# Graph attention: gathered keys and values, summed messages, residual and normalisation

A Trainium2 kernel in Tile, and a series of changes to it. Each change is traced through the code, then its result is given.

The kernel first builds a key/value table `kv_tab` in DRAM, then walks 101 groups of 2048 edges, each split into quads of 512; the main loop covers groups 0 to 99 and a tail finishes group 100. GpSimd gathers sender rows into 16 `kv` slots, TensorE and ScalarE compute the edge networks, and VectorE forms scores and messages. TensorE then sums the messages with one-hot matrices into a window of 128 receiver rows per group and carries the previous window into the next. Most windows wait in the list `ready` to be normalised, then in `written`, and leave by DMA to `out`, where consecutive windows overlap. `manual_schedule` fixes each engine's program order, tracked dependencies, `add_manual_dep` and a `wait_ge` for the rows of `load_rows` supply the waits, and an `Else` block recomputes `out` from `kv_tab` and the inputs when `general` is not 0.

## The inputs

The reference program's inputs, by name, type and shape:

~~~text
x: float32 [6250, 128]
src: int32 [206250]
dst: int32 [206250]
edge_attr_32: float32 [206250, 32]
edge_attr_32_n2: float32 [206250, 32]
edge_weight: float32 [206250]
L0_gnn_rad_W1: float32 [32, 128]
L0_gnn_rad_b1: float32 [128]
L0_gnn_rad_W2: float32 [128, 128]
L0_gnn_rad_b2: float32 [128]
L0_gnn_sph_W1: float32 [32, 128]
L0_gnn_sph_b1: float32 [128]
L0_gnn_sph_W2: float32 [128, 128]
L0_gnn_sph_b2: float32 [128]
L0_gnn_Wq: float32 [128, 128]
L0_gnn_Wk: float32 [128, 128]
L0_gnn_Wv: float32 [128, 128]
~~~

## The kernel

This version passes the check below.

~~~python
import math
from contextlib import ExitStack
import numpy as np
import concourse.bass as bass
import concourse.tile as tile
from concourse import mybir
from concourse.bass import ds
from concourse.masks import make_identity
from concourse._compat import with_exitstack
F32 = mybir.dt.float32
BF16 = mybir.dt.bfloat16
U8 = mybir.dt.uint8
I32 = mybir.dt.int32
AF = mybir.ActivationFunctionType
OP = mybir.AluOpType
AX = mybir.AxisListType
PSUM = bass.MemoryType.PSUM
DRAM = bass.MemoryType.DRAM
SP = mybir.EngineType.SP
ACT = mybir.EngineType.Activation
WAIT = mybir.DependencyInfo(mybir.DependencyClass.Sync, mybir.DependencyReason.DATA)
P = 128
N = 6250
D = 128
HEADS = 8
HD = D // HEADS
R = 32
E = 206250
GT = 16
QT = 4
NQ = GT // QT
NG = math.ceil(E / (P * GT))
NT = NG * GT
EG = P * GT
EQ = P * QT
QUADS = math.ceil(E / EQ)
NB = math.ceil(N / P)
NBC = 7
ROWS = (NB + 1) * P
W = 32
LB = 4
ROW_BYTES = 2 * D * 4
XQ = 10
RING = 16
ROW_TILES = 52
ROW_FIRST = 20
ROW_LAST = 392
ROW_LEAD = 8
ROW_UNIT = 32
ROW_ACT = 64
XU = 4
WRITE_LAG = 3
READY_LAG = 2
MAGIC = float(0x5f3759df)
ROW_SEMS = 8
CHECK = 20
XL = 3
NEIGHBORS = 16.0
EPS = 1e-5
SCALE = 1.0 / (math.sqrt(HD) * NEIGHBORS)
@with_exitstack
def gnn_kernel(ctx, tc, x, src, dst, weight, edges, rad_W1, rad_b1, rad_W2, rad_b2,
               sph_W1, sph_b1, sph_W2, sph_b2, Wq, Wk, Wv, out):
    nc = tc.nc
    const = ctx.enter_context(tc.tile_pool(name="const", bufs=1))
    dram = ctx.enter_context(tc.tile_pool(name="dram", bufs=1, space=DRAM))
    kv_tab = dram.tile([NB * P, 2 * D], F32, name="kv_tab")
    rel_lin = dram.tile([NT, P], BF16, name="rel_lin")
    acc = dram.tile([ROWS, D], F32, name="acc")
    wkv = const.tile([P, 2 * D], F32, name="wkv")
    wq = const.tile([P, D], F32, name="wq")
    dst_i = const.tile([P, NT], I32, name="dst_i")
    src_i = const.tile([P, NT], I32, name="src_i")
    src_x = const.tile([P, math.ceil(XQ / NQ) * GT], I32, name="src_x")
    at_i = const.tile([ROW_TILES, P], I32, name="at_i")
    scale = const.tile([P, NT], F32, name="scale")
    w1 = const.tile([P, D], F32, name="w1")
    w2 = const.tile([P, 2, D], F32, name="w2")
    b1 = const.tile([P, 2], F32, name="b1")
    b2 = const.tile([P, 2], F32, name="b2")
    bsum = const.tile([P, 1], F32, name="bsum")
    brow = const.tile([3, QT, D], BF16, name="brow")
    onesb = const.tile([3, P], BF16, name="onesb")
    ident = const.tile([P, P], F32, name="ident")
    col = const.tile([P, P], F32, name="col")
    row = const.tile([P, 1], F32, name="row")
    roww = const.tile([P, 1], F32, name="roww")
    ones = const.tile([P, P], F32, name="ones")
    eps = const.tile([P, 1], F32, name="eps")
    rel = const.tile([P, NT], F32, name="rel")
    gb_i = const.tile([1, NG], I32, name="gb_i")
    off = const.tile([P, NG, NQ], F32, name="off")
    rowq = const.tile([P, NG], F32, name="rowq")
    rowp = const.tile([P, NG], F32, name="rowp")
    gb = const.tile([P, NG], F32, name="gb")
    step = const.tile([P, NG - 1], F32, name="step")
    ends = const.tile([P, 8], F32, name="ends")
    general = const.tile([1, 1], I32, name="general")
    gp = ctx.enter_context(tc.tile_pool(name="group", bufs=2))
    ep = ctx.enter_context(tc.tile_pool(name="edge", bufs=2))
    aux = ctx.enter_context(tc.tile_pool(name="aux", bufs=1, space=PSUM))
    side = aux.tile([P, QT * P], F32, name="side")
    colp, rowwp = side[:, :P], side[:, P:P + 1]
    alphas = side[:, 2 * P:2 * P + QT * HEADS].rearrange("p (t h) -> p t h", h=HEADS)
    def quad_of(name, bufs, width=D):
        return ep.tile([P, QT, width], F32, name=name, bufs=bufs)
    def gather(o, table, index):
        return nc.gpsimd.indirect_dma_start(
            out=o, out_offset=None, in_=table,
            in_offset=bass.IndirectOffsetOnAxis(ap=index, axis=0))
    order = [g * NQ + j for g in range(NG) for j in (0, 2, 1, 3) if g * NQ + j < QUADS]
    row_at = [ROW_FIRST + (n + 1) * (ROW_LAST - ROW_FIRST) // ROW_TILES for n in range(ROW_TILES)]
    row_quads = {order[i] for i in row_at}
    row_of = {}
    row_done = {}
    rows_left = {SP: [], ACT: []}
    row_sems = [tc.alloc_semaphore(f"rows_{n}") for n in range(ROW_SEMS)]
    row_count = [0] * ROW_SEMS
    def next_rows(engine, n):
        left = rows_left[engine]
        while n > 0 and left:
            row = next(left[0], None)
            if row is None:
                left.pop(0)
                continue
            row()
            n -= 1
    r_of = {}
    feats_of, relb_of, act_of, kv_of, hot_of, hotT_of, x_of, q_of, msg_of = ({} for _ in range(9))
    po_of, part_of, to_of, tot_of, xT_of, y0_of, kq_of, pick_of, pq_of, pw_of = ({} for _ in range(10))
    def gathers(q, marks=()):
        kv = quad_of("kv", RING, 2 * D)
        for t in range(QT - 1 if q in row_quads else QT):
            o = gather(kv[:, t, :], kv_tab, src_i[:, q * QT + t:q * QT + t + 1])
            if marks:
                tc.add_manual_dep(o.ins, marks[t].ins.name, WAIT, reason="no gather ahead of TensorE")
        kv_of[q] = kv
    def load_rows(i):
        k = next((k for k in range(ROW_TILES) if i <= row_at[k] - ROW_LEAD), None)
        start = None if k is None else (row_at[k - 1] if k else ROW_FIRST) - ROW_LEAD + 1
        if k is None or i < start:
            return
        q = order[row_at[k]]
        slots = row_at[k] - ROW_LEAD + 1 - start
        table = kv_tab.bitcast(U8).rearrange("(o n) b -> o (n b)", o=1)
        def rows_by(engine, name, a, b):
            for e in range(a, b, ROW_UNIT):
                m = min(ROW_UNIT, b - e)
                rows = nc.values_load_multi_w_load_instructions(
                    at_i[k:k + 1, e:e + m], engines=(name,), min_val=0,
                    max_val=(N - 1) * ROW_BYTES,
                    skip_runtime_bounds_check_because="senders are nodes")[1]
                for p, r in zip(range(e, e + m), rows):
                    yield lambda p=p, r=r: signalled(engine.dma_start(
                        row_of[q][p:p + 1, 0, :].bitcast(U8), table[:, ds(r, ROW_BYTES)]))
        def signalled(o):
            tc.no_tile_sem_insts.add(o.ins.name)
            tc.add_to_no_dep_group(f"rows_{q}", o.ins)
            o.then_inc(row_sems[k % ROW_SEMS], 16)
            row_count[k % ROW_SEMS] += 16
            row_done[q] = row_sems[k % ROW_SEMS], row_count[k % ROW_SEMS]
        n = P - ROW_ACT
        if i == start:
            row_of[q] = quad_of("wide", 3, P)[:, :2, :].rearrange("p t d -> p (t d)")[:, None, :]
            rows_left[SP].append(rows_by(nc.sync, SP, 0, n))
            rows_left[ACT].append(rows_by(nc.scalar, ACT, n, P))
        for engine, m in ((SP, n), (ACT, ROW_ACT)):
            a, b = (math.ceil(m * j / slots) for j in (i - start, i - start + 1))
            next_rows(engine, b - a)
    def kv_parts(q, t):
        if q not in row_quads:
            return [(t, kv_of[q][:, t, :])]
        return [(slice(0, QT - 1), kv_of[q][:, :QT - 1, :]), (slice(QT - 1, QT), row_of[q])]
    def load_feats(g, mark=None):
        feats_of[g] = gp.tile([P, EG // 2], F32, name="feats", bufs=3)
        o = nc.sync.dma_start(feats_of[g], edges[g])
        if mark is not None:
            tc.add_manual_dep(o.ins, mark.ins.name, WAIT, reason="one signal of TensorE a quad")
    def quads_in(g):
        return min(NQ, QUADS - g * NQ)
    def load_rel(g, pool, bufs):
        relb_of[g] = pool.tile([P, EQ], BF16, name="relb", bufs=bufs)
        r = rel_lin[g * GT:(g + 1) * GT, :].rearrange("(j t) e -> j (t e)", j=NQ)
        nc.sync.dma_start(relb_of[g], r[:, None, :].to_broadcast([NQ, W, EQ]))
    made = []
    def pick(g):
        n = quads_in(g)
        pick_of[g] = gp.tile([P, NQ, W], F32, name="pick")
        nc.vector.tensor_tensor(
            pick_of[g][:, :n, :], colp[:, None, :W].to_broadcast([P, n, W]),
            off[:, g, :n, None].to_broadcast([P, n, W]), op=OP.is_equal)
    def turn_q(g, pt):
        n = quads_in(g)
        o = nc.tensor.matmul(pt[:, :n * W], x_of[g], pick_of[g][:, :n, :], start=True, stop=True)
        for m in made:
            tc.declare_no_dep(o.ins, m.ins, reason="VectorE has read it")
        xT_of[g] = gp.tile([P, P], F32, name="xT")
        return lambda: nc.scalar.activation(xT_of[g][:, :n * W], pt[:, :n * W], AF.Copy)
    def make_q(g, pt):
        n = quads_in(g) * W
        nc.tensor.matmul(pt[:n, :D], xT_of[g][:, :n], wq, start=True, stop=True)
        q_of[g] = gp.tile([P, D], F32, name="q")
        return lambda: nc.scalar.activation(q_of[g][:n, :], pt[:n, :D], AF.Copy)
    def one_hots_T(g):
        hotT_of[g] = gp.tile([P, EQ], F32, name="hotT")
        nc.vector.tensor_tensor(hotT_of[g], relb_of[g], rowwp.to_broadcast([P, EQ]),
                                op=OP.is_equal)
    def one_hots(g):
        hot_of[g] = gp.tile([P, GT, W], F32, name="hot", bufs=3)
        nc.vector.tensor_tensor(
            hot_of[g], rel[:, g * GT:(g + 1) * GT, None].to_broadcast([P, GT, W]),
            colp[:, None, :W].to_broadcast([P, GT, W]), op=OP.is_equal)
    def rows_from(table, at):
        return table.bitcast(U8).rearrange("n b -> (n b)")[ds(at, P * D * 4)].rearrange(
            "(p b) -> p b", p=P)
    def load_x(g, mark=None):
        if g not in r_of:
            n = min(XU, NG - g)
            rows = nc.values_load_multi_w_load_instructions(
                gb_i[:1, g:g + n], engines=(SP,), min_val=0, max_val=(N - P) * D * 4,
                skip_runtime_bounds_check_because="the table is clamped to it")[1]
            r_of.update(zip(range(g, g + n), rows))
        x_of[g] = gp.tile([P, D], F32, name="x", bufs=XL + 4)
        o = nc.sync.dma_start(x_of[g].bitcast(U8), rows_from(x, r_of[g]))
        if mark is not None:
            tc.add_manual_dep(o.ins, mark.ins.name, WAIT, reason="one signal of TensorE a quad")
    manual = ctx.enter_context(ExitStack())
    manual.enter_context(tc.manual_schedule())
    nc.sync.dma_start(src_x, src[:, :math.ceil(XQ / NQ) * GT])
    nc.scalar.dma_start(wkv[:, :D], Wk)
    nc.scalar.dma_start(wkv[:, D:], Wv)
    nc.scalar.dma_start(wq, Wq)
    make_identity(nc, ident)
    nc.gpsimd.iota(col, pattern=[[1, P]], base=0, channel_multiplier=0,
                   allow_small_or_imprecise_dtypes=True)
    nc.gpsimd.iota(row, pattern=[[1, 1]], base=0, channel_multiplier=1,
                   allow_small_or_imprecise_dtypes=True)
    nc.vector.memset(ones, 1.0)
    nc.vector.memset(eps, EPS)
    lit = const.tile([P, 1], F32, name="lit")
    nc.scalar.activation(lit, eps, AF.Silu)
    nc.vector.memset(ends, 0.0)
    nc.vector.memset(onesb, 1.0)
    with tc.tile_pool(name="nodes", bufs=1) as nodes, \
            tc.tile_pool(name="nodes_ps", bufs=2, space=PSUM) as nps:
        chunks = [(c, min(QT, NB - c)) for c in range(0, NB, QT)]
        quads_x = order[:XQ]
        xs_of = {}
        smalls = []
        for i, (w, b, bb) in enumerate(((rad_W2, rad_b1, rad_b2), (sph_W2, sph_b1, sph_b2))):
            smalls += [(w2[:, i, :], w), (b1[:, i:i + 1], b[:, None]), (b2[:, i:i + 1], bb[:, None])]
        for i, w in enumerate((rad_W1, sph_W1, rad_W1, sph_W1)):
            smalls.append((w1[i * R:(i + 1) * R, :], w))
        def load_nodes(k):
            c, n = chunks[k]
            xs = ep.tile([P, EQ], F32, name="act", bufs=8).rearrange("p (t d) -> p t d", d=D)
            xs_of[k] = xs
            full = min(n, N // P - c)
            if full > 0:
                nc.sync.dma_start(xs[:, :full, :],
                                  x[c * P:(c + full) * P, :].rearrange("(p n) d -> p n d", p=P))
            if full < n:
                nc.vector.memset(xs[:, full, :], 0.0)
                nc.sync.dma_start(xs[:N - (c + full) * P, full, :], x[(c + full) * P:, :])
        def gather_x(q):
            xs_of[q, "x"] = xs = quad_of("msg", XQ)
            for t in range(QT):
                gather(xs[:, t, :], x, src_x[:, q * QT + t:q * QT + t + 1])
        def turn(k, n):
            pt = nps.tile([P, QT, P], F32, name="pt", bufs=3)
            for i in range(n):
                nc.tensor.transpose(pt[:, i, :], xs_of[k][:, i, :], ident)
            xT_of[k] = nodes.tile([P, QT, P], F32, name="xT", bufs=4)
            nc.scalar.activation(xT_of[k][:, :n, :], pt[:, :n, :], AF.Copy)
        def k_and_v(k, n):
            kvs = quad_of("kv", RING, 2 * D)
            for h in range(0, n, 2):
                m = min(2, n - h)
                pk = nps.tile([P, 2, 2 * D], F32, name="pk", bufs=3)
                for i in range(m):
                    nc.tensor.matmul(pk[:, i, :], xT_of[k][:, h + i, :], wkv, start=True, stop=True)
                nc.vector.tensor_copy(kvs[:, h:h + m, :], pk[:, :m, :])
            return kvs
        def store(k, kvs):
            c, n = chunks[k]
            nc.sync.dma_start(kv_tab[c * P:(c + n) * P, :].rearrange("(p n) d -> p n d", p=P),
                              kvs[:, :n, :])
        qb = nodes.tile([P, NG, NQ], F32, name="qb")
        relT = nodes.tile([P, math.ceil(NT / P), P], BF16, name="relT")
        df = rel[:1, :NG * NQ]
        b_in = nodes.tile([3, 2, D], F32, name="b_in")
        b_left = nodes.tile([3, D], F32, name="b_left")
        b_part = nodes.tile([3, D], BF16, name="b_part")
        b_all = nodes.tile([3, D], F32, name="b_all")
        b_row = nodes.tile([3, 3], F32, name="b_row")
        for i, b in enumerate((rad_b2, sph_b2)):
            smalls.append((b_in[:, i, :], b[None, :].to_broadcast([3, D])))
        def bias_rows():
            nc.vector.tensor_tensor(b_left, b_in[:, 0, :], b_in[:, 1, :], op=OP.add)
            for i in range(3):
                nc.vector.tensor_copy(b_part, b_left)
                nc.vector.tensor_scalar(b_row[:, i:i + 1], row[:3], float(i), None, op0=OP.is_equal)
                if i == 0:
                    nc.vector.tensor_scalar(b_all, b_part, b_row[:, 0:1], None, op0=OP.mult)
                else:
                    nc.vector.scalar_tensor_tensor(b_all, b_part, b_row[:, i:i + 1], b_all,
                                                   op0=OP.mult, op1=OP.add)
                if i < 2:
                    nc.vector.tensor_tensor(b_left, b_left, b_part, op=OP.subtract)
            nc.vector.tensor_copy(brow, b_all[:, None, :].to_broadcast([3, QT, D]))
        rows_f = nodes.tile([P, ROW_TILES], F32, name="rows_f")
        def row_bytes():
            for k, i in enumerate(row_at):
                c = order[i] * QT + QT - 1
                nc.vector.tensor_scalar(rows_f[:, k:k + 1], src_i[:, c:c + 1],
                                        float(ROW_BYTES), None, op0=OP.mult)
        def turn_rows():
            pt = nps.tile([P, QT, P], F32, name="pt", bufs=3)
            nc.tensor.transpose(pt[:ROW_TILES, 0, :], rows_f, ident)
            nc.vector.tensor_copy(at_i, pt[:ROW_TILES, 0, :])
        def firsts():
            nc.vector.tensor_copy(df, dst_i[:1, ::QT])
        def starts():
            pq = nps.tile([P, NG * NQ], F32, name="pb", bufs=1)
            nc.tensor.matmul(pq, ones[:1, :], df, start=True, stop=True)
            nc.vector.tensor_scalar(qb.rearrange("p g j -> p (g j)"), pq, float(N - W), 0.0,
                                    op0=OP.min, op1=OP.max)
        def receivers(part):
            g = slice(part * NG // 4, (part + 1) * NG // 4)
            t = slice(g.start * GT, g.stop * GT)
            relv = rel[:, t].rearrange("p (g j t) -> p g j t", j=NQ, t=QT)
            nc.vector.tensor_copy(rel[:, t], dst_i[:, t])
            nc.vector.tensor_tensor(
                relv, relv, qb[:, g, :, None].to_broadcast([P, g.stop - g.start, NQ, QT]),
                op=OP.subtract)
        def tables():
            nc.vector.tensor_scalar(gb, qb[:, :, 0], float(N - P), None, op0=OP.min)
            nc.vector.tensor_scalar(gb_i, gb[:1], float(D * 4), None, op0=OP.mult)
            load_x(0)
            for j in range(NQ):
                b = slice(j * W, (j + 1) * W)
                nc.vector.tensor_scalar(roww[b, :], row[b, :], float(j * W), None, op0=OP.subtract)
                nc.vector.tensor_tensor(rowq[b], qb[b, :, j], gb[b], op=OP.subtract)
            nc.vector.tensor_scalar(rowq, rowq, roww, None, op0=OP.add)
            nc.vector.tensor_tensor(off, gb[:, :, None].to_broadcast([P, NG, NQ]), qb, op=OP.subtract)
            nc.vector.tensor_scalar(off, off, row, None, op0=OP.add)
            nc.vector.tensor_copy(rowwp, roww)
            nc.vector.tensor_copy(colp, col)
        def steps():
            nc.vector.tensor_tensor(step, gb[:, 1:], gb[:, :NG - 1], op=OP.subtract)
            nc.vector.tensor_scalar(rowp[:, 1:], step, -1.0, row, op0=OP.mult, op1=OP.add)
            nc.vector.memset(rowp[:, :1], -1.0)
        def turn_rel(t):
            n = min(P, NT - t)
            pt = nps.tile([P, QT, P], F32, name="pt", bufs=3)
            nc.tensor.transpose(pt[:n, 0, :], rel[:, t:t + n], ident)
            nc.scalar.activation(relT[:n, t // P, :], pt[:n, 0, :], AF.Copy)
        def store_rel(a, b):
            for i, n in ((slice(a, min(b, NT // P)), P), (slice(NT // P, b), NT % P)):
                if i.start < i.stop:
                    t = slice(i.start * P, i.start * P + (i.stop - i.start) * n)
                    nc.sync.dma_start(rel_lin[t, :].rearrange("(n p) e -> p n e", p=n), relT[:n, i, :])
        def first_rel():
            turn_rel(0)
            store_rel(0, 1)
        AHEAD = RING - 2
        beside = {3: [firsts], 4: [starts], 5: [lambda: receivers(0)], 6: [tables],
                  7: [first_rel], 11: [steps]}
        q0 = []
        def first_q(f):
            q0.append(nps.tile([P, NG * NQ], F32, name="pb", bufs=1)[:, :P])
            f(0, q0[-1])()
        n = len(chunks)
        beside.update({n + 1: [lambda: pick(0)], n + 2: [lambda: first_q(turn_q), lambda: one_hots_T(0)],
                       n + 3: [lambda: one_hots(0)], n + 4: [lambda: first_q(make_q)], n + 5: [bias_rows],
                       n + 6: [row_bytes], n + 7: [turn_rows]})
        for part in range(1, 4):
            beside.setdefault(7 + part, []).append(lambda part=part: receivers(part))
        for q in quads_x:
            gather_x(q)
        warm = nps.tile([P, NG * NQ], F32, name="pb", bufs=1)
        for _ in range(12):
            nc.tensor.transpose(warm[:, :P], ident, ident)
        for k in range(8):
            load_nodes(k)
            if k == 5:
                nc.sync.dma_start(dst_i, dst)
        work = [(k, n) for k, (c, n) in enumerate(chunks)] + [((q, "x"), QT) for q in quads_x]
        turn(*work[0])
        turn(*work[1])
        for i, (k, n) in enumerate(work):
            if i + 2 < len(work):
                turn(*work[i + 2])
            kvs = k_and_v(k, n)
            for o, w in smalls[i:i + 1]:
                nc.scalar.dma_start(o, w)
            if i >= len(chunks):
                kv_of[k[0]] = kvs
                a = (i - len(chunks)) * 5 // 4
                for t in range(a * P + P, min(((i - len(chunks) + 1) * 5 // 4 + 1) * P, NT), P):
                    turn_rel(t)
                for f in beside.get(i, []):
                    f()
                continue
            store(k, kvs)
            if k + 8 < len(chunks):
                load_nodes(k + 8)
            if k == 4:
                nc.sync.dma_start(src_i, src)
            for f in beside.get(k, []):
                f()
            if i == len(chunks) - 1:
                load_rel(0, gp, 1)
                load_feats(0)
                nc.sync.dma_start(scale, weight)
        for q in order[XQ:AHEAD]:
            gathers(q)
        nc.vector.tensor_tensor(bsum, b2[:, 0:1], b2[:, 1:2], op=OP.add)
        store_rel(1, math.ceil(NT / P))
        nc.vector.tensor_scalar(scale, scale, SCALE, None, op0=OP.mult)
    with tc.tile_pool(name="ps", bufs=1, space=PSUM) as pp, tc.tile_pool(name="loop", bufs=1) as lp:
        def hidden_of(q, i):
            g, j = divmod(q, NQ)
            r0, c0 = 2 * R * (j // 2) + i * R, EQ * (j % 2)
            act_of[q, i] = pp.tile([P, EQ], F32, name="ph", bufs=2)
            return nc.tensor.matmul(act_of[q, i], w1[r0:r0 + R, :],
                                    feats_of[g][r0:r0 + R, c0:c0 + EQ], start=True, stop=True)
        def q_at_edges(q):
            g, j = divmod(q, NQ)
            b = slice(j * W, (j + 1) * W)
            pq_of[q] = pp.tile([P, EQ], F32, name="pq", bufs=2).rearrange("p (t d) -> p t d", d=D)
            made.clear()
            for t in range(QT):
                o = nc.tensor.matmul(pq_of[q][:, t, :], hotT_of[g][b, t * P:(t + 1) * P],
                                     q_of[g][b, :], start=True, stop=True)
                made.append(o)
            return o
        def after(o, mark, reason="one signal of TensorE a quad"):
            tc.add_manual_dep(o.ins, mark.ins.name, WAIT, reason=reason)
        def behind(o, marks, k):
            if marks:
                after(o, marks[k], "a signal of TensorE behind the quad's own")
        def first_layers(q):
            return [hidden_of(q, i) for i in range(2)][-1]
        def silus(q, mark, marks=(), between=None):
            for i in range(2):
                act = ep.tile([P, EQ], F32, name="act", bufs=8)
                o = nc.scalar.activation(act, act_of[q, i], AF.Silu, bias=b1[:, i:i + 1])
                if i == 0:
                    after(o, mark)
                else:
                    behind(o, marks, 0)
                act_of[q, i] = act
                if i == 0 and between:
                    between()
        def weigh(q):
            pw = pp.tile([P, EQ], F32, name="pw", bufs=2)
            nc.tensor.matmul(pw, onesb, brow.rearrange("p t d -> p (t d)"), start=True, stop=False)
            pw = pw_of[q] = pw.rearrange("p (t d) -> p t d", d=D)
            marks = []
            for t in range(QT):
                for i in range(2):
                    o = nc.tensor.matmul(pw[:, t, :], act_of[q, i][:, t * P:(t + 1) * P], w2[:, i, :],
                                         start=False, stop=(t == QT - 1 and i == 1))
                    marks.append(o)
            return marks
        def multiply(q, mark=None, t=slice(0, QT)):
            if t.start == 0:
                kq_of[q] = quad_of("kq", 3)
            if t.start == 0 and q in row_done:
                o = nc.vector.wait_ge(*row_done[q])
                tc.declare_fence(o.ins, group=f"rows_{q}")
            for u, kv in kv_parts(q, t):
                o = nc.vector.tensor_tensor(kq_of[q][:, u, :], pq_of[q][:, u, :], kv[:, :, :D],
                                            op=OP.mult)
                if mark is not None:
                    after(o, mark)
        def scores(q, t=slice(0, QT), marks=(), weighted=True):
            n = t.stop - t.start
            m = kq_of[q][:, t, :]
            nc.vector.tensor_tensor(m, pw_of[q][:, t, :], m, op=OP.mult)
            alpha = alphas[:, t, :]
            o = nc.vector.tensor_reduce(alpha, m.rearrange("p t (h e) -> p t h e", e=HD), AX.X, OP.add)
            behind(o, marks, 1)
            if not weighted:
                return alpha
            o = nc.vector.tensor_tensor(
                alpha, alpha,
                scale[:, q * QT + t.start:q * QT + t.stop, None].to_broadcast([P, n, HEADS]),
                op=OP.mult)
            behind(o, marks, 2)
            return alpha
        def messages(q, alpha, t=slice(0, QT), marks=()):
            if t.start == 0:
                msg_of[q] = quad_of("msg", XQ)
            for u, kv in kv_parts(q, t):
                n = u.stop - u.start
                o = nc.vector.tensor_tensor(
                    msg_of[q][:, u, :].rearrange("p t (h e) -> p t h e", e=HD),
                    kv[:, :, D:].rearrange("p t (h e) -> p t h e", e=HD),
                    alpha[:, u.start - t.start:u.stop - t.start, :, None].to_broadcast(
                        [P, n, HEADS, HD]), op=OP.mult)
                behind(o, marks, 3)
        def sum_quads(g, t, j=None):
            if g not in po_of:
                po_of[g] = pp.tile([P, D], F32, name="po")
            for j in range(NQ) if j is None else (j,):
                o = nc.tensor.matmul(po_of[g][j * W:(j + 1) * W, :], hot_of[g][:, j * QT + t, :],
                                     msg_of[g * NQ + j][:, t, :], start=(t == 0), stop=(t == QT - 1))
            return o
        def wide_one_hots(q):
            t = slice(q * QT, (q + 1) * QT)
            d = gp.tile([P, QT], F32, name="d", bufs=NQ)
            nc.vector.tensor_copy(d, dst_i[:, t])
            nc.vector.tensor_scalar(d, d, gb[:, q // NQ:q // NQ + 1], None, op0=OP.subtract)
            hot_of[q, "wide"] = quad_of("wide", 3, P)
            nc.vector.tensor_tensor(hot_of[q, "wide"], d[:, :, None].to_broadcast([P, QT, P]),
                                    colp[:, None, :].to_broadcast([P, QT, P]), op=OP.is_equal)
        def weigh_wide(q):
            for t in range(QT):
                hot = hot_of[q, "wide"][:, t, :]
                nc.scalar.activation(hot, hot, AF.Identity, scale=scale[:, q * QT + t:q * QT + t + 1],
                                     bias=ends[:, 7:8])
        def sum_wide(q, t, start=False, stop=False):
            nc.tensor.matmul(po_of[q // NQ], hot_of[q, "wide"][:, t, :], msg_of[q][:, t, :],
                             start=start, stop=stop)
        def place(g):
            to = to_of[g] = gp.tile([P, 2, P], F32, name="to" if g < NG - 2 else f"to_{NG - g}",
                                    bufs=2 if g < NG - 2 else 1)
            if g < NG - 1:
                nc.vector.tensor_scalar(to[:, 0, :], colp, rowq[:, g:g + 1], None, op0=OP.is_equal)
            nc.vector.tensor_scalar(to[:, 1, :], colp, rowp[:, g:g + 1], None, op0=OP.is_equal)
        def part_sums(g):
            n = quads_in(g) * W
            part_of[g] = gp.tile([P, D], F32, name="part")
            nc.scalar.activation(part_of[g][:n, :], po_of[g][:n, :], AF.Copy)
        def sum_group(g):
            n, part, to = quads_in(g) * W, part_of[g], to_of[g]
            ph = pp.tile([P, EQ], F32, name="pq", bufs=2)
            nc.tensor.matmul(ph[:, :D], to[:n, 0, :], part[:n, :], start=True, stop=(g == 0))
            if g:
                nc.tensor.matmul(ph[:, :D], to[:, 1, :], tot_of[g - 1], start=False, stop=True)
            tot_of[g] = gp.tile([P, D], F32, name="tot")
            return lambda: nc.scalar.activation(tot_of[g], ph[:, :D], AF.Copy)
        def first_of(g):
            return max(g - (g - (NG - LB)) % LB, 0)
        def moments(g, total, adder=nc.vector, added=False):
            first = first_of(g)
            if g == first:
                y0_of[g] = (gp.tile([P, LB, D], F32, name="y0"), gp.tile([P, LB, 2], F32, name="mv"))
            y0, mv = y0_of[first]
            k = g - first
            if not added:
                adder.tensor_tensor(y0[:, k, :], total, x_of[g], op=OP.add)
            st = gp.tile([P, 6], F32, name="st")
            nc.vector.bn_stats(st, total if added else y0[:, k, :])
            nc.vector.bn_aggr(mv[:, k, :], st)
        def roots(a, b):
            first = first_of(a)
            sd = gp.tile([P, LB], F32, name="sd")
            nc.scalar.activation(sd[:, :b - a], y0_of[first][1][:, a - first:b - first, 1], AF.Sqrt,
                                 bias=eps)
            return sd
        def shifts(a, b, rs):
            first, n = first_of(a), b - a
            shift = gp.tile([P, LB], F32, name="shift")
            nc.vector.scalar_tensor_tensor(shift[:, :n], y0_of[first][1][:, a - first:b - first, 0],
                                           -1.0, rs[:, :n], op0=OP.mult, op1=OP.mult)
            return shift
        def scaled(g, rs, shift, slot):
            y = y0_of[first_of(g)][0][:, g - first_of(g), :]
            nc.scalar.activation(y, y, AF.Identity, scale=rs, bias=shift)
            written.append((g, y, slot))
        def normalize(a, b, sd):
            rs = gp.tile([P, LB], F32, name="rs")
            nc.vector.reciprocal(rs[:, :b - a], sd[:, :b - a])
            shift = shifts(a, b, rs)
            for g in range(a, b):
                scaled(g, rs[:, g - a:g - a + 1], shift[:, g - a:g - a + 1], 0)
        def inverse_roots(a, b):
            n = b - a
            v = gp.tile([P, LB], F32, name="v")[:, :n]
            nc.vector.tensor_scalar(v, y0_of[a][1][:, :n, 1], EPS, None, op0=OP.add)
            rs = gp.tile([P, LB], F32, name="rs")
            r = rs[:, :n]
            nc.vector.tensor_scalar(r.bitcast(I32), v.bitcast(I32), -0.5, MAGIC, op0=OP.mult, op1=OP.add)
            h = gp.tile([P, LB], F32, name="h")[:, :n]
            for _ in range(3):
                nc.vector.tensor_tensor(h, r, r, op=OP.mult)
                nc.vector.scalar_tensor_tensor(h, h, -0.5, v, op0=OP.mult, op1=OP.mult)
                nc.vector.scalar_tensor_tensor(r, h, 1.5, r, op0=OP.add, op1=OP.mult)
            shift = shifts(a, b, rs)
            for g in range(a, b):
                ready.append((g, rs[:, g - a:g - a + 1], shift[:, g - a:g - a + 1]))
            ready_at.append((b + 1) * NQ + NQ - 1 + READY_LAG)
        def statistics(g):
            moments(g, tot_of[g])
            if g < NG - LB and first_of(g + 1) > g:
                inverse_roots(first_of(g), g + 1)
        def write_rows(n=1, slot=None):
            for _ in range(min(n, len(written))):
                if slot is not None and slot < written[0][2] + WRITE_LAG:
                    return
                g, y, _ = written.pop(0)
                nc.sync.dma_start(rows_from(out, r_of.pop(g)), y.bitcast(U8))
        def outside(o, values, low, high):
            lo = gp.tile([values.shape[0], 2], F32, name="lo", bufs=2)
            nc.vector.tensor_reduce(lo[:, 0:1], values, AX.X, OP.min)
            nc.vector.tensor_reduce(lo[:, 1:2], values, AX.X, OP.max)
            nc.vector.tensor_scalar(lo[:, 0:1], lo[:, 0:1], float(low), None, op0=OP.is_lt)
            nc.vector.scalar_tensor_tensor(o, lo[:, 1:2], float(high), lo[:, 0:1],
                                           op0=OP.is_gt, op1=OP.add)
        checks = [lambda: outside(ends[:, 0:1], rel, 0, W - 1),
                  lambda: outside(ends[:, 1:2], rowq, 0, P - 1),
                  lambda: outside(ends[:, 2:3], step, 0, P),
                  lambda: outside(ends[:, 3:4], gb[:, :1], 0, 0),
                  lambda: outside(ends[:, 4:5], gb[:, NG - 1:], N - P, N - P)]
        def verdict():
            pe = pp.tile([P, D], F32, name="po")
            nc.tensor.matmul(pe[:1, :8], ones[:, :1], ends, start=True, stop=True)
            found = gp.tile([1, 1], F32, name="found")
            nc.vector.tensor_reduce(found, pe[:1, :8], AX.X, OP.add)
            nc.vector.tensor_scalar(general, found, 0.0, None, op0=OP.is_gt)
        written, ready, ready_at = [], [], []
        load_feats(1)
        load_rel(1, lp, 4)
        load_feats(2)
        load_rel(2, lp, 4)
        for g in range(1, XL):
            load_x(g)
        silus(order[0], first_layers(order[0]))
        pick(1)
        q_at_edges(order[0])
        silus(order[1], first_layers(order[1]))
        multiply(order[0])
        marks = weigh(order[0])
        mark = marks[-1]
        for g in range(NG - 1):
            for slot, j in enumerate((0, 2, 1, 3)):
                q = g * NQ + j
                i = g * NQ + slot
                turned, past, old = None, mark, marks
                if slot == 0 and g == CHECK + len(checks) + 1:
                    verdict()
                if slot == 0:
                    turned = turn_q(g + 1, pp.tile([P, EQ], F32, name="pq", bufs=2))
                if slot == 1 and 2 <= g:
                    turned = sum_group(g - 2)
                if slot == 2:
                    turned = make_q(g + 1, pp.tile([P, EQ], F32, name="pq", bufs=2))
                if 1 <= g:
                    for t in ((), (0, 1), (2,), (3,))[slot]:
                        mark = sum_quads(g - 1, t)
                first_layers(order[i + 2])
                mark = q_at_edges(order[i + 1])
                marks = weigh(order[i + 1])
                def copies():
                    if turned:
                        turned()
                    if 1 <= g and slot == 3:
                        part_sums(g - 1)
                silus(order[i + 2], mark, marks, copies)
                if ready and ready_at[-1] <= i:
                    scaled(*ready.pop(0), i)
                if i + AHEAD < len(order):
                    gathers(order[i + AHEAD], old[-QT:])
                multiply(order[i + 1], mark)
                messages(q, scores(q, marks=marks), marks=marks)
                if slot == 0:
                    if g + XL < NG:
                        load_x(g + XL, past)
                if slot == 2:
                    if g + 3 < NG:
                        load_feats(g + 3, past)
                if slot == 3 and g + 3 < NG:
                    load_rel(g + 3, lp, 4)
                if slot == 0 and 1 <= g:
                    one_hots(g)
                if slot == 1:
                    one_hots_T(g + 1)
                    if g + 2 < NG:
                        pick(g + 2)
                if slot == 2 and 1 <= g:
                    place(g - 1)
                write_rows(1, i)
                if slot == (3 if g < NG - 2 else 2):
                    if 2 <= g:
                        statistics(g - 2)
                if slot == 3:
                    if CHECK <= g < CHECK + len(checks):
                        checks[g - CHECK]()
                if g == NG - 3 and slot in (0, 2):
                    wide_one_hots(order[slot // 2 - 3])
                if g == NG - 2 and slot == 0:
                    wide_one_hots(order[-1])
                    n = nc.values_load(general, min_val=0, max_val=1)
                    place(g)
                    place(NG - 1)
                if g == NG - 3 and slot in (1, 3):
                    weigh_wide(order[slot // 2 - 3])
                if g == NG - 2 and slot == 1:
                    weigh_wide(order[-1])
                load_rows(i)
        g, (a, b, c) = NG - 1, order[-3:]
        halves = (slice(0, QT // 2), slice(QT // 2, QT))
        first_layers(c)
        mark = q_at_edges(b)
        marks = weigh(b)
        turned = sum_group(g - 2)
        for t in range(QT):
            sum_quads(g - 1, t)
        silus(c, mark, marks)
        while ready:
            scaled(*ready.pop(0), 0)
        sd = roots(g - 3, g - 2)
        turned()
        part_sums(g - 1)
        messages(a, scores(a, weighted=False))
        multiply(b, mark)
        normalize(g - 3, g - 2, sd)
        write_rows(len(written))
        mark = q_at_edges(c)
        turned = sum_group(g - 1)
        marks = weigh(c)
        turned()
        po_of[g] = pp.tile([P, EQ], F32, name="ph", bufs=2)[:, :D]
        nc.tensor.matmul(po_of[g], ident, x_of[g], start=True, stop=False)
        for t in range(QT):
            sum_wide(a, t)
        nc.tensor.matmul(po_of[g], to_of[g][:, 1, :], tot_of[g - 1], start=False, stop=False)
        messages(b, scores(b, weighted=False))
        for t in range(QT):
            sum_wide(b, t)
        moments(g - 2, tot_of[g - 2], nc.gpsimd)
        multiply(c, mark)
        moments(g - 1, tot_of[g - 1], nc.gpsimd)
        sd = roots(g - 2, g)
        normalize(g - 2, g, sd)
        write_rows(len(written))
        alpha = scores(c, weighted=False)
        for h in halves:
            messages(c, alpha[:, h], h)
            for t in range(h.start, h.stop):
                sum_wide(c, t, stop=(t == QT - 1))
        moments(g, po_of[g], added=True)
        sd = roots(g, g + 1)
        rs = gp.tile([P, LB], F32, name="rs")
        nc.vector.reciprocal(rs[:, 0:1], sd[:, 0:1])
        ys, mv = y0_of[first_of(g)]
        y = ys[:, LB - 1, :]
        assert not written and not ready
        nc.vector.tensor_scalar(y, po_of[g], mv[:, LB - 1, 0:1], rs[:, 0:1], op0=OP.subtract, op1=OP.mult)
        nc.sync.dma_start(out[N - P:, :], y)
    manual.close()
    def scatter_add(index, values):
        nc.gpsimd.indirect_dma_start(out=acc, out_offset=bass.IndirectOffsetOnAxis(ap=index, axis=0),
                                     in_=values, in_offset=None, compute_op=OP.add)
    def general_group(g):
        with tc.tile_pool(name="lg", bufs=1) as lg, tc.tile_pool(name="lb", bufs=1) as lb, \
                tc.tile_pool(name="lps", bufs=1, space=PSUM) as pp:
            feats = lg.tile([P, EG // 2], F32, name="feats_l")
            nc.sync.dma_start(feats, edges[ds(g, 1)].rearrange("o p e -> (o p) e"))
            cols = ds(g * GT, GT)
            src_g = lg.tile([P, GT], I32, name="src_g")
            nc.vector.tensor_copy(src_g, src_i[:, cols])
            dst_g = lg.tile([P, GT], I32, name="dst_g")
            nc.vector.tensor_copy(dst_g, dst_i[:, cols])
            dstf_g = lg.tile([P, GT], F32, name="dstf_g")
            nc.vector.tensor_copy(dstf_g, dst_g)
            scale_g = lg.tile([P, GT], F32, name="scale_g")
            nc.vector.tensor_copy(scale_g, scale[:, cols])
            for j in range(NQ):
                kv = lb.tile([P, QT, 2 * D], F32, name="kv_l")
                qe = lb.tile([P, QT, D], F32, name="qe_l")
                xe = lb.tile([P, QT, D], F32, name="xe_l")
                for t in range(j * QT, (j + 1) * QT):
                    gather(kv[:, t % QT, :], kv_tab, src_g[:, t:t + 1])
                    gather(xe[:, t % QT, :], x, dst_g[:, t:t + 1])
                px = pp.tile([P, QT, P], F32, name="px_l")
                for t in range(QT):
                    nc.tensor.transpose(px[:, t, :], xe[:, t, :], ident)
                nc.vector.tensor_copy(xe, px)
                pq = pp.tile([P, QT, D], F32, name="pq_l")
                for t in range(QT):
                    nc.tensor.matmul(pq[:, t, :], xe[:, t, :], wq, start=True, stop=True)
                nc.vector.tensor_copy(qe, pq)
                r0, c0 = 2 * R * (j // 2), EQ * (j % 2)
                act = lb.tile([P, 2, EQ], F32, name="act_l")
                for i in range(2):
                    ph = pp.tile([P, EQ], F32, name="ph_l")
                    r = slice(r0 + i * R, r0 + (i + 1) * R)
                    nc.tensor.matmul(ph, w1[r, :], feats[r, c0:c0 + EQ], start=True, stop=True)
                    nc.scalar.activation(act[:, i, :], ph, AF.Silu, bias=b1[:, i:i + 1])
                pt = pp.tile([P, EQ], F32, name="pt_l")
                for i in range(2):
                    nc.tensor.matmul(pt, w2[:, i, :], act[:, i, :], start=(i == 0), stop=(i == 1))
                wt = act[:, 0, :]
                nc.vector.tensor_scalar(wt, pt, bsum, None, op0=OP.add)
                pw = pp.tile([P, QT, D], F32, name="pw_l")
                for t in range(QT):
                    nc.tensor.transpose(pw[:, t, :], wt[:, t * P:(t + 1) * P], ident)
                m = qe
                nc.vector.tensor_tensor(m, qe, kv[:, :, :D], op=OP.mult)
                nc.vector.tensor_tensor(m, m, pw, op=OP.mult)
                alpha = lb.tile([P, QT, HEADS], F32, name="alpha_l")
                nc.vector.tensor_reduce(alpha, m.rearrange("p t (h e) -> p t h e", e=HD), AX.X, OP.add)
                nc.vector.tensor_tensor(
                    alpha, alpha,
                    scale_g[:, j * QT:(j + 1) * QT, None].to_broadcast([P, QT, HEADS]), op=OP.mult)
                msg = xe
                nc.vector.tensor_tensor(
                    msg.rearrange("p t (h e) -> p t h e", e=HD),
                    kv[:, :, D:].rearrange("p t (h e) -> p t h e", e=HD),
                    alpha[:, :, :, None].to_broadcast([P, QT, HEADS, HD]), op=OP.mult)
                for t in range(QT):
                    d = dstf_g[:, j * QT + t:j * QT + t + 1]
                    pd = pp.tile([P, P], F32, name="pd")
                    nc.tensor.transpose(pd, d.to_broadcast([P, P]), ident)
                    same = lb.tile([P, P], F32, name="same")
                    nc.vector.tensor_scalar(same, pd, d, None, op0=OP.is_equal)
                    earlier = lb.tile([P, P], F32, name="earlier")
                    nc.vector.tensor_tensor(earlier, same, before, op=OP.mult)
                    to = lb.tile([P, 4], F32, name="to")
                    nc.vector.tensor_reduce(to[:, 0:1], earlier, AX.X, OP.max)
                    nc.vector.tensor_tensor(to[:, 1:2], spare, d, op=OP.subtract)
                    nc.vector.tensor_tensor(to[:, 2:3], to[:, 1:2], to[:, 0:1], op=OP.mult)
                    to_i = lb.tile([P, 1], I32, name="to_i")
                    nc.vector.tensor_tensor(to_i, to[:, 2:3], d, op=OP.add)
                    ps = pp.tile([P, D], F32, name="ps_l")
                    nc.tensor.matmul(ps, same, msg[:, t, :], start=True, stop=True)
                    part = lb.tile([P, D], F32, name="part_l")
                    nc.scalar.activation(part, ps, AF.Copy)
                    scatter_add(to_i, part)
    def general_rows(r):
        with tc.tile_pool(name="ln", bufs=1) as lp:
            a = lp.tile([P, D], F32, name="a")
            nc.sync.dma_start(a, acc[ds(r, P), :])
            st = lp.tile([P, 6], F32, name="st_l")
            nc.vector.bn_stats(st, a)
            mv = lp.tile([P, 2], F32, name="mv_l")
            nc.vector.bn_aggr(mv, st)
            sd = lp.tile([P, 1], F32, name="sd_l")
            nc.scalar.activation(sd, mv[:, 1:2], AF.Sqrt, bias=eps)
            rs = lp.tile([P, 1], F32, name="rs_l")
            nc.vector.reciprocal(rs, sd)
            y = lp.tile([P, D], F32, name="y_l")
            nc.vector.tensor_scalar(y, a, mv[:, 0:1], rs, op0=OP.subtract, op1=OP.mult)
            nc.sync.dma_start(out[ds(r, P), :], y)
    with tc.If(n == 0, preferred_fallthrough_block=False) as held:
        pass
    with held.Else():
        before = const.tile([P, P], F32, name="before")
        nc.vector.tensor_scalar(before, col, row, None, op0=OP.is_lt)
        spare = const.tile([P, 1], F32, name="spare")
        nc.vector.tensor_scalar(spare, row, float(NB * P), None, op0=OP.add)
        nc.sync.dma_start(acc[:N, :], x)
        with tc.For_i(0, NG, 1) as g:
            general_group(g)
        with tc.For_i(0, N - P, P) as r:
            general_rows(r)
        general_rows(N - P)
_WEIGHTS = ["rad_W1", "rad_b1", "rad_W2", "rad_b2", "sph_W1", "sph_b1", "sph_W2", "sph_b2",
            "Wq", "Wk", "Wv"]
def _columns(v, mode):
    return np.pad(np.asarray(v), (0, NT * P - E), mode=mode).reshape(NT, P).T
def _features(*both):
    halves = [np.pad(np.asarray(v), ((0, NT * P - E), (0, 0))).reshape(NG, 2, EG // 2, R)
              for v in both]
    return np.stack(halves, axis=2).transpose(0, 1, 2, 4, 3).reshape(NG, P, EG // 2)
def kernel(**inputs):
    import concourse.bacc as bacc
    from concourse.bass_utils import run_bass_kernel_spmd
    given = {
        "x": inputs["x"],
        "src": _columns(inputs["src"], "edge"),
        "dst": _columns(inputs["dst"], "edge"),
        "weight": _columns(inputs["edge_weight"], "constant"),
        "edges": _features(inputs["edge_attr_32"], inputs["edge_attr_32_n2"]),
        **{w: inputs["L0_gnn_" + w] for w in _WEIGHTS},
    }
    nc = bacc.Bacc("TRN2", target_bir_lowering=False, num_devices=1)
    arrays, args = {}, []
    for name, v in given.items():
        v = np.ascontiguousarray(v)
        arrays[f"in_{name}"] = v
        args.append(nc.dram_tensor(f"in_{name}", v.shape, mybir.dt.from_np(v.dtype),
                                   kind="ExternalInput").ap())
    out = nc.dram_tensor("out_0", (N, D), F32, kind="ExternalOutput").ap()
    with tile.TileContext(nc) as tc:
        gnn_kernel(tc, *args, out)
    return run_bass_kernel_spmd(nc, [arrays], core_ids=[0]).results[0]["out_0"]
~~~

## The check

Each version is built for the chip and then run in the instruction-level simulator with its race detector on. The run must end, and the outputs must be finite and agree with the reference within bounds. A version can fail by a data race (a PSUM bank conflict among them), a semaphore race, a deadlock, NaN or inf, wrong values, a read of memory that it has not written, or a refusal by the build. The simulator fills memory that was never written with NaN and refuses most reads of bytes that still belong to an earlier tile. Tile gives a tile its slot at its first write; tiles of one tag take their slots in the order in which the code first writes them, while other ready work may be reordered; a deadlock over slots is found when the kernel is built.

## Change 1, to the kernel above

~~~diff
--- before.py
+++ after.py
@@ -718,7 +718,7 @@
         messages(a, scores(a, weighted=False))
         multiply(b, mark)
         normalize(g - 3, g - 2, sd)
-        write_rows(len(written))
+        write_rows()
         mark = q_at_edges(c)
         turned = sum_group(g - 1)
         marks = weigh(c)
@@ -736,7 +736,7 @@
         moments(g - 1, tot_of[g - 1], nc.gpsimd)
         sd = roots(g - 2, g)
         normalize(g - 2, g, sd)
-        write_rows(len(written))
+        write_rows(2)
         alpha = scores(c, weighted=False)
         for h in halves:
             messages(c, alpha[:, h], h)
@@ -748,7 +748,6 @@
         nc.vector.reciprocal(rs[:, 0:1], sd[:, 0:1])
         ys, mv = y0_of[first_of(g)]
         y = ys[:, LB - 1, :]
-        assert not written and not ready
         nc.vector.tensor_scalar(y, po_of[g], mv[:, LB - 1, 0:1], rs[:, 0:1], op0=OP.subtract, op1=OP.mult)
         nc.sync.dma_start(out[N - P:, :], y)
     manual.close()
~~~

The change makes the first `write_rows` call after the main loop issue one write, makes the second issue two, and removes the assertion that `written` and `ready` are empty. Two things are to be checked: whether those calls together issue a write for every group still in `written`, and whether writes to overlapping rows of `out` land in group order, ahead of the last DMA to `out[N - P:, :]`.

`statistics(96)` runs at `g` = 98, slot 3, which is `i` = 395, and puts groups 93 to 96 in `ready` with a `ready_at` of 397. `scaled` takes 93, 94 and 95 at `i` = 397, 398 and 399, and `while ready:` takes 96. `WRITE_LAG` holds group 93 until `i` = 400, but the loop ends at 399. With 97 from `normalize(g - 3, g - 2, sd)`, `written` holds five groups. `write_rows()` pops 93, the next `normalize` appends 98 and 99, and `write_rows(2)` pops 94 and 95. Groups 96 to 99 stay in the list.

`written.pop(0)` keeps group order, and the tracked write-after-write on `out` puts the issued DMAs ahead of `out[N - P:, :]`, which begins at row 6122. At the average of E / N = 33 edges per receiver, group 95 starts near row 5896 and its 128 rows end near 6024. No DMA covers the rows between that end and 6122. With `general` at 0 the `Else` block does not write them either, so they keep the NaN fill.

Verdict: it produces NaN or inf.

Result: the version produced NaN or inf.

~~~text
output 0 (6250, 128): relative error nan (under 2e-2 is asked for); farthest at (6026, 0): nan for -1.0024359226226807; 12288 of 800000 elements are not finite
~~~

## Change 2, to the kernel above

~~~diff
--- before.py
+++ after.py
@@ -50,7 +50,6 @@
 ROW_ACT = 64
 XU = 4
 WRITE_LAG = 3
-READY_LAG = 2
 MAGIC = float(0x5f3759df)
 ROW_SEMS = 8
 CHECK = 20
@@ -592,7 +591,6 @@
             shift = shifts(a, b, rs)
             for g in range(a, b):
                 ready.append((g, rs[:, g - a:g - a + 1], shift[:, g - a:g - a + 1]))
-            ready_at.append((b + 1) * NQ + NQ - 1 + READY_LAG)
         def statistics(g):
             moments(g, tot_of[g])
             if g < NG - LB and first_of(g + 1) > g:
@@ -621,7 +619,7 @@
             found = gp.tile([1, 1], F32, name="found")
             nc.vector.tensor_reduce(found, pe[:1, :8], AX.X, OP.add)
             nc.vector.tensor_scalar(general, found, 0.0, None, op0=OP.is_gt)
-        written, ready, ready_at = [], [], []
+        written, ready = [], []
         load_feats(1)
         load_rel(1, lp, 4)
         load_feats(2)
@@ -660,7 +658,7 @@
                     if 1 <= g and slot == 3:
                         part_sums(g - 1)
                 silus(order[i + 2], mark, marks, copies)
-                if ready and ready_at[-1] <= i:
+                if ready:
                     scaled(*ready.pop(0), i)
                 if i + AHEAD < len(order):
                     gathers(order[i + AHEAD], old[-QT:])
@@ -710,8 +708,6 @@
         for t in range(QT):
             sum_quads(g - 1, t)
         silus(c, mark, marks)
-        while ready:
-            scaled(*ready.pop(0), 0)
         sd = roots(g - 3, g - 2)
         turned()
         part_sums(g - 1)
~~~

The change removes `READY_LAG` and `ready_at`, so that `scaled` takes an entry whenever `ready` is non-empty, and deletes the loop that drained `ready` after the main loop. Two things are to be checked: whether every entry of `ready` is consumed before the main loop ends, and whether each `scaled` reads finished `rs` and `shift` values and a `y0` slice whose statistics were already taken.

`statistics` calls `inverse_roots` in slot 3 of an iteration, after that iteration's `if ready:`. A block has at most four entries, one is taken per iteration, and the next block comes 16 iterations later. The last block, groups 93 to 96, enters at `i` = 395, so `i` = 396, 397, 398 and 399 take all four. `statistics(97)` adds none, because `g < NG - LB` asks for 97 < 97. `ready` is empty when the loop ends.

`scaled` runs on ScalarE and reads `rs` and `shift`, which VectorE wrote earlier in program order; the tracked read-after-write makes ScalarE wait for them. Both come from `mv`, which `bn_aggr` writes after `bn_stats` has read the `y0` slice, so the in-place update follows the statistics. `rs` and `shift` have two slots each, and the slot of the last block is taken again only by the second `normalize`, after all four reads.

Group 93 is written at `i` = 399. The two `write_rows(len(written))` calls issue 94 to 97, then 98 and 99, so the assertion holds.

Verdict: it passes the check.

Result: the version passed the check.

## Change 3, on top of change 2

~~~diff
--- before.py
+++ after.py
@@ -678,13 +678,15 @@
                     one_hots_T(g + 1)
                     if g + 2 < NG:
                         pick(g + 2)
-                if slot == 2 and 1 <= g:
-                    place(g - 1)
-                write_rows(1, i)
+                    if 1 <= g:
+                        place(g - 1)
+                write_rows()
                 if slot == (3 if g < NG - 2 else 2):
                     if 2 <= g:
                         statistics(g - 2)
                 if slot == 3:
+                    if g + 1 < NG - 1:
+                        one_hots(g + 1)
                     if CHECK <= g < CHECK + len(checks):
                         checks[g - CHECK]()
                 if g == NG - 3 and slot in (0, 2):
~~~

The change moves `place(g - 1)` to slot 1, lets `write_rows` write without the slot lag, and adds a `one_hots(g + 1)` call in slot 3 beside the existing `one_hots(g)`. Two things are to be checked: whether the three `hot` slots serve both allocations per group without displacing a tile that `sum_quads` still reads, and whether each early write of `out` waits for its `scaled` activation.

`hot` has `bufs=3`. Each of the groups 1 to 99 is now built in slot 3 of the group before and again in slot 0 of its own; the second call rebinds `hot_of[g]`, so the first copy is never read. From the second copy of group g, the next allocations are the first copy of g + 1, the second of g + 1 and the first of g + 2; none before the first of g + 2 can need its slot. That write comes in slot 3 of group g + 1, behind `sum_quads(g, 3)`, the last reader, in the same iteration. Any wait for the slot is for a matmul issued earlier. `place(g - 1)` in slot 1 takes the `to` slot of group g - 3, last read by `sum_group` four iterations before.

`write_rows()` can pop an entry that `scaled` appended in the same iteration. The DMA reads `y`, which ScalarE writes, so a tracked wait holds it until the activation is done. The Trainium skill, "DMA: Bandwidth & Descriptors", says a shared queue does not order two DMAs' writes; the tracked write-after-write on `out` supplies completion waits. Groups 93 to 96 leave at `i` = 396 to 399, and the tail writes 97 to 99.

Verdict: it passes the check.

Result: the version passed the check.

## Change 4, on top of change 2

~~~diff
--- before.py
+++ after.py
@@ -714,7 +714,7 @@
         messages(a, scores(a, weighted=False))
         multiply(b, mark)
         normalize(g - 3, g - 2, sd)
-        write_rows(len(written))
+        write_rows()
         mark = q_at_edges(c)
         turned = sum_group(g - 1)
         marks = weigh(c)
@@ -732,7 +732,7 @@
         moments(g - 1, tot_of[g - 1], nc.gpsimd)
         sd = roots(g - 2, g)
         normalize(g - 2, g, sd)
-        write_rows(len(written))
+        write_rows(2)
         alpha = scores(c, weighted=False)
         for h in halves:
             messages(c, alpha[:, h], h)
@@ -744,7 +744,6 @@
         nc.vector.reciprocal(rs[:, 0:1], sd[:, 0:1])
         ys, mv = y0_of[first_of(g)]
         y = ys[:, LB - 1, :]
-        assert not written and not ready
         nc.vector.tensor_scalar(y, po_of[g], mv[:, LB - 1, 0:1], rs[:, 0:1], op0=OP.subtract, op1=OP.mult)
         nc.sync.dma_start(out[N - P:, :], y)
     manual.close()
~~~

The change makes the first `write_rows` call after the main loop issue one write and the second issue two, and removes the closing assertion on `written` and `ready`. Two things are to be checked: whether no group's rows remain in `written` after the second call, and whether `ready` is already empty when the main loop ends, so that every group before the tail has been scaled.

Groups 93 to 96 enter `ready` at `i` = 395 and are scaled at `i` = 396, 397, 398 and 399. `write_rows(1, i)` waits three iterations after scaling, so of these four only group 93 leaves inside the loop, at `i` = 399. `written` holds 94, 95 and 96 there, and `normalize(g - 3, g - 2, sd)` makes it four with 97. `write_rows()` pops 94. The second `normalize` appends 98 and 99, which gives five entries, and `write_rows(2)` pops 95 and 96. Groups 97, 98 and 99 remain, and no later line pops the list.

`ready` is empty at the end of the loop, so every group was scaled; the loss is in the writes alone. The last DMA covers rows 6122 to 6249. Group 96 begins at edge 196608, with 9642 edges left; at 33 edges per receiver on average its window starts near row 5958 and ends near row 6085. The rows from there up to 6121 get no DMA. With `general` at 0 nothing else writes `out`, so these rows are read back as NaN. Rows of group 96's window that receive edges of group 97 also lack those messages.

Verdict: it produces NaN or inf.

Result: the version produced NaN or inf.

~~~text
output 0 (6250, 128): relative error nan (under 2e-2 is asked for); farthest at (6085, 0): nan for -0.7876849174499512; 4736 of 800000 elements are not finite
~~~

## Change 5, on top of change 2

~~~diff
--- before.py
+++ after.py
@@ -177,8 +177,8 @@
             tc.add_manual_dep(o.ins, mark.ins.name, WAIT, reason="one signal of TensorE a quad")
     def quads_in(g):
         return min(NQ, QUADS - g * NQ)
-    def load_rel(g, pool, bufs):
-        relb_of[g] = pool.tile([P, EQ], BF16, name="relb", bufs=bufs)
+    def load_rel(g):
+        relb_of[g] = gp.tile([P, EQ], BF16, name="relb", bufs=4)
         r = rel_lin[g * GT:(g + 1) * GT, :].rearrange("(j t) e -> j (t e)", j=NQ)
         nc.sync.dma_start(relb_of[g], r[:, None, :].to_broadcast([NQ, W, EQ]))
     made = []
@@ -409,7 +409,7 @@
             for f in beside.get(k, []):
                 f()
             if i == len(chunks) - 1:
-                load_rel(0, gp, 1)
+                load_rel(0)
                 load_feats(0)
                 nc.sync.dma_start(scale, weight)
         for q in order[XQ:AHEAD]:
@@ -417,7 +417,7 @@
         nc.vector.tensor_tensor(bsum, b2[:, 0:1], b2[:, 1:2], op=OP.add)
         store_rel(1, math.ceil(NT / P))
         nc.vector.tensor_scalar(scale, scale, SCALE, None, op0=OP.mult)
-    with tc.tile_pool(name="ps", bufs=1, space=PSUM) as pp, tc.tile_pool(name="loop", bufs=1) as lp:
+    with tc.tile_pool(name="ps", bufs=1, space=PSUM) as pp:
         def hidden_of(q, i):
             g, j = divmod(q, NQ)
             r0, c0 = 2 * R * (j // 2) + i * R, EQ * (j % 2)
@@ -621,9 +621,9 @@
             nc.vector.tensor_scalar(general, found, 0.0, None, op0=OP.is_gt)
         written, ready = [], []
         load_feats(1)
-        load_rel(1, lp, 4)
+        load_rel(1)
         load_feats(2)
-        load_rel(2, lp, 4)
+        load_rel(2)
         for g in range(1, XL):
             load_x(g)
         silus(order[0], first_layers(order[0]))
@@ -671,7 +671,7 @@
                     if g + 3 < NG:
                         load_feats(g + 3, past)
                 if slot == 3 and g + 3 < NG:
-                    load_rel(g + 3, lp, 4)
+                    load_rel(g + 3)
                 if slot == 0 and 1 <= g:
                     one_hots(g)
                 if slot == 1:
@@ -714,7 +714,7 @@
         messages(a, scores(a, weighted=False))
         multiply(b, mark)
         normalize(g - 3, g - 2, sd)
-        write_rows(len(written))
+        write_rows()
         mark = q_at_edges(c)
         turned = sum_group(g - 1)
         marks = weigh(c)
@@ -732,7 +732,7 @@
         moments(g - 1, tot_of[g - 1], nc.gpsimd)
         sd = roots(g - 2, g)
         normalize(g - 2, g, sd)
-        write_rows(len(written))
+        write_rows(2)
         alpha = scores(c, weighted=False)
         for h in halves:
             messages(c, alpha[:, h], h)
@@ -744,7 +744,6 @@
         nc.vector.reciprocal(rs[:, 0:1], sd[:, 0:1])
         ys, mv = y0_of[first_of(g)]
         y = ys[:, LB - 1, :]
-        assert not written and not ready
         nc.vector.tensor_scalar(y, po_of[g], mv[:, LB - 1, 0:1], rs[:, 0:1], op0=OP.subtract, op1=OP.mult)
         nc.sync.dma_start(out[N - P:, :], y)
     manual.close()
~~~

The change allocates all `relb` tiles from `gp` with four buffers, drops the `loop` pool, fixes the two `write_rows` calls after the main loop at one and two writes, and removes the closing assertion. Two things are to be checked: whether the four `relb` slots fit in SBUF and are reused only after `one_hots_T` has read them, and whether the fixed counts empty `written`.

A `relb` tile is 512 BF16 values, 1 KiB per partition, so four slots add 3 KiB to `gp`. Reuse is safe: `load_rel(g + 3)` takes the slot of group g - 1, which `one_hots_T` read ten iterations earlier, or before the loop for group 0. `gp` is entered on `ctx` and stays open through the `Else` block, whereas the dropped `loop` pool closed before it.

With tiles padded to 32 bytes, `const` takes 36,992 bytes per partition, `gp` 44,224 and `ep` 114,688, together 195,904. The Trainium skill, "SBUF — State Buffer", gives about 208 KiB usable, or 212,992 bytes. `lg` takes 4,352, which leaves about 12,700. `lb` asks for 4,096 each for `kv_l` and `act_l`, 2,048 each for `qe_l` and `xe_l`, and 1,728 for the rest: 14,016 bytes. The pool of `general_group` cannot be placed, and the build stops.

The fixed counts are a second fault. `written` holds 94 to 97 at the first call; one write, two more entries and two writes leave 97, 98 and 99. That would show only in a run, so the refusal comes first.

Verdict: the build refuses it.

Result: the version was refused by the build.

~~~text
ValueError: Not enough space for pool "lb" with 13.6875 kb per partition, max_allocated=0 in MemoryType.SB. There was 12.28125 kb per partition left
  Pool allocated at kernel.py:754
  line 885, in kernel: gnn_kernel(tc, *args, out)
~~~

## Change 6, on top of change 2

~~~diff
--- before.py
+++ after.py
@@ -714,7 +714,7 @@
         messages(a, scores(a, weighted=False))
         multiply(b, mark)
         normalize(g - 3, g - 2, sd)
-        write_rows(len(written))
+        write_rows()
         mark = q_at_edges(c)
         turned = sum_group(g - 1)
         marks = weigh(c)
@@ -744,7 +744,6 @@
         nc.vector.reciprocal(rs[:, 0:1], sd[:, 0:1])
         ys, mv = y0_of[first_of(g)]
         y = ys[:, LB - 1, :]
-        assert not written and not ready
         nc.vector.tensor_scalar(y, po_of[g], mv[:, LB - 1, 0:1], rs[:, 0:1], op0=OP.subtract, op1=OP.mult)
         nc.sync.dma_start(out[N - P:, :], y)
     manual.close()
~~~

The change makes the first `write_rows` call after the main loop issue a single write, leaves the second at `len(written)`, and removes the closing assertion on `written` and `ready`. Two things are to be checked: whether the second call issues every remaining write before the last DMA to `out[N - P:, :]`, and whether the `y0` slices of the postponed writes keep their values until those DMAs have read them.

Groups 93 to 96 are scaled at `i` = 396 to 399, and the three-iteration lag lets only 93 out, at 399. After `normalize(g - 3, g - 2, sd)`, `written` holds 94, 95, 96 and 97. `write_rows()` pops 94. The second `normalize` appends 98 and 99, and `write_rows(len(written))` evaluates to five and pops 95 to 99 in order. Both calls stand before the DMA to `out[N - P:, :]`. These DMAs carry no exemption from tracking, so overlapping writes of `out` wait for the earlier ones and the final rows land last.

`first_of` puts 93 to 96 in one `y0` tile and 97 to 100 in another. `y0` has two slots, and `moments` allocates only when `g == first`, so after group 97 there is no further allocation to take a slot. Within the second tile, 97, 98 and 99 use slices 0, 1 and 2, and the last `tensor_scalar` writes slice `LB - 1` = 3. Nothing writes a postponed slice after its `scaled`. Every DMA therefore reads the normalised values, and the removed assertion would have found both lists empty.

Verdict: it passes the check.

Result: the version passed the check.

## Change 7, on top of change 6

~~~diff
--- before.py
+++ after.py
@@ -714,7 +714,7 @@
         messages(a, scores(a, weighted=False))
         multiply(b, mark)
         normalize(g - 3, g - 2, sd)
-        write_rows()
+        write_rows(len(written))
         mark = q_at_edges(c)
         turned = sum_group(g - 1)
         marks = weigh(c)
@@ -732,7 +732,7 @@
         moments(g - 1, tot_of[g - 1], nc.gpsimd)
         sd = roots(g - 2, g)
         normalize(g - 2, g, sd)
-        write_rows(len(written))
+        write_rows(2)
         alpha = scores(c, weighted=False)
         for h in halves:
             messages(c, alpha[:, h], h)
~~~

The change makes the first `write_rows` call after the main loop issue everything in `written` and makes the second issue exactly two writes. Two things are to be checked: whether `written` holds no more than two entries when the second call runs, and whether overlapping rows of `out` are written in group order, ahead of the last DMA to `out[N - P:, :]`.

At the end of the main loop `written` holds groups 94, 95 and 96, since 93 was scaled at `i` = 396 and left at 399. `normalize(g - 3, g - 2, sd)` covers one group, 97, and makes four entries. `write_rows(len(written))` pops all four, so the list is empty. Between the two calls the only append comes from `normalize(g - 2, g, sd)`, whose range is 98 and 99. `moments` appends nothing, and `ready` was emptied at `i` = 399, so no other `scaled` runs. The list has exactly two entries, and `write_rows(2)` takes both.

`written.append` and `written.pop(0)` make the order 94, 95, 96, 97, 98, 99. The windows overlap, and for each row the value of the last group that covers it is the complete one. Only `load_rows` marks its DMAs with `no_tile_sem_insts`; these writes are tracked, so a DMA onto rows of `out` waits until the earlier write has completed. The DMA to `out[N - P:, :]` is issued after both calls and falls under the same rule, so rows 6122 to 6249 end with group 100's values.

Verdict: it passes the check.

Result: the version passed the check.

## Change 8, on top of change 6

~~~diff
--- before.py
+++ after.py
@@ -177,8 +177,8 @@
             tc.add_manual_dep(o.ins, mark.ins.name, WAIT, reason="one signal of TensorE a quad")
     def quads_in(g):
         return min(NQ, QUADS - g * NQ)
-    def load_rel(g, pool, bufs):
-        relb_of[g] = pool.tile([P, EQ], BF16, name="relb", bufs=bufs)
+    def load_rel(g):
+        relb_of[g] = gp.tile([P, EQ], BF16, name="relb", bufs=4)
         r = rel_lin[g * GT:(g + 1) * GT, :].rearrange("(j t) e -> j (t e)", j=NQ)
         nc.sync.dma_start(relb_of[g], r[:, None, :].to_broadcast([NQ, W, EQ]))
     made = []
@@ -409,7 +409,7 @@
             for f in beside.get(k, []):
                 f()
             if i == len(chunks) - 1:
-                load_rel(0, gp, 1)
+                load_rel(0)
                 load_feats(0)
                 nc.sync.dma_start(scale, weight)
         for q in order[XQ:AHEAD]:
@@ -417,7 +417,7 @@
         nc.vector.tensor_tensor(bsum, b2[:, 0:1], b2[:, 1:2], op=OP.add)
         store_rel(1, math.ceil(NT / P))
         nc.vector.tensor_scalar(scale, scale, SCALE, None, op0=OP.mult)
-    with tc.tile_pool(name="ps", bufs=1, space=PSUM) as pp, tc.tile_pool(name="loop", bufs=1) as lp:
+    with tc.tile_pool(name="ps", bufs=1, space=PSUM) as pp:
         def hidden_of(q, i):
             g, j = divmod(q, NQ)
             r0, c0 = 2 * R * (j // 2) + i * R, EQ * (j % 2)
@@ -621,9 +621,9 @@
             nc.vector.tensor_scalar(general, found, 0.0, None, op0=OP.is_gt)
         written, ready = [], []
         load_feats(1)
-        load_rel(1, lp, 4)
+        load_rel(1)
         load_feats(2)
-        load_rel(2, lp, 4)
+        load_rel(2)
         for g in range(1, XL):
             load_x(g)
         silus(order[0], first_layers(order[0]))
@@ -671,7 +671,7 @@
                     if g + 3 < NG:
                         load_feats(g + 3, past)
                 if slot == 3 and g + 3 < NG:
-                    load_rel(g + 3, lp, 4)
+                    load_rel(g + 3)
                 if slot == 0 and 1 <= g:
                     one_hots(g)
                 if slot == 1:
@@ -744,6 +744,7 @@
         nc.vector.reciprocal(rs[:, 0:1], sd[:, 0:1])
         ys, mv = y0_of[first_of(g)]
         y = ys[:, LB - 1, :]
+        assert not written and not ready
         nc.vector.tensor_scalar(y, po_of[g], mv[:, LB - 1, 0:1], rs[:, 0:1], op0=OP.subtract, op1=OP.mult)
         nc.sync.dma_start(out[N - P:, :], y)
     manual.close()
~~~

The change allocates every `relb` tile from `gp` with four buffers, drops the `loop` pool, and restores the closing assertion that `written` and `ready` are empty. Two things are to be checked: whether four `relb` slots fit in SBUF beside the `nodes` pool and are reused only after `one_hots_T` has read them, and whether both lists are empty when the assertion runs.

`relb` takes 1 KiB per partition, so `gp` with four slots is 44,224 bytes. Beside it stand `const` with 36,992 and `ep` with 114,688, together 195,904; `nodes` adds 15,712, which makes 211,616. The Trainium skill, "SBUF — State Buffer", gives about 208 KiB usable, 212,992 bytes, so this phase fits. `load_rel(g + 3)` reuses the slot of group g - 1, read by `one_hots_T` ten iterations before, or before the loop for group 0.

After the loop `written` holds 94, 95, 96 and then 97. `write_rows()` pops 94, and `write_rows(len(written))` pops 95 to 99. `ready` emptied at `i` = 399, so the assertion holds.

What decides is the `Else` block. `gp` is entered on `ctx` and is still open there with all four `relb` slots, while `nodes` has closed. `lg` takes 4,352 bytes on top of the 195,904, which leaves about 12,700. `lb` needs 12,288 for `kv_l`, `qe_l`, `xe_l` and `act_l` and 1,728 for `alpha_l`, `same`, `earlier`, `to`, `to_i` and `part_l`: 14,016 bytes. There is no room for the pool, and the build refuses the kernel.

Verdict: the build refuses it.

Result: the version was refused by the build.

~~~text
ValueError: Not enough space for pool "lb" with 13.6875 kb per partition, max_allocated=0 in MemoryType.SB. There was 12.28125 kb per partition left
  Pool allocated at kernel.py:755
  line 886, in kernel: gnn_kernel(tc, *args, out)
~~~
